# Agent attention block with group norms, depthwise convolution and residual

A Trainium2 kernel in raw Bass, and a series of changes to it. Each change is traced through the code, then its result is given.

The kernel first builds two bias tables in DRAM, then handles one image per pass of `image`: all but the last under `Fori`, the last as straight code. For each image the Tensor engine forms q, v and k by 1x1 convolutions, scores 49 agents per head in four head pairs, sums agent values, then attends 448 positions at a time with a depthwise term and a projection. The Vector engine does statistics, score sums and maxima, the Scalar engine does PSUM copies and exponentials, the GpSimd engine does affines and scaling, and the Sync queue does the loads and stores. Scores, transposes, convolutions and sums each have two PSUM banks, and `R1` is reused for agent scores, query scores and query biases. Order across engines comes only from counting semaphores, whose per-image targets `Count.at` computes from the image index.

## The inputs

The reference program's inputs, by name, type and shape:

~~~text
x: float32 [32, 256, 56, 56]
L0_conv_q_w: float32 [256, 256]
L0_conv_q_gw: float32 [256]
L0_conv_q_gb: float32 [256]
L0_conv_k_w: float32 [256, 256]
L0_conv_k_gw: float32 [256]
L0_conv_k_gb: float32 [256]
L0_conv_v_w: float32 [256, 256]
L0_conv_v_gw: float32 [256]
L0_conv_v_gb: float32 [256]
L0_conv_p_w: float32 [256, 256]
L0_conv_p_gw: float32 [256]
L0_conv_p_gb: float32 [256]
L0_conv_dwc_w: float32 [256, 1, 3, 3]
L0_conv_dwc_b: float32 [256]
L0_conv_an_bias: float32 [8, 49, 7, 7]
L0_conv_na_bias: float32 [8, 49, 7, 7]
L0_conv_ah_bias: float32 [1, 8, 49, 56, 1]
L0_conv_aw_bias: float32 [1, 8, 49, 1, 56]
L0_conv_ha_bias: float32 [1, 8, 56, 1, 49]
L0_conv_wa_bias: float32 [1, 8, 1, 56, 49]
~~~

## The kernel

This version passes the check below.

~~~python
from contextlib import ExitStack
import numpy as np
import concourse.bass as bass
from concourse import mybir
F32 = mybir.dt.float32
ALU = mybir.AluOpType
ACT = mybir.ActivationFunctionType
AX = mybir.AxisListType
P = 128
C = 256
HALVES = C // P
H = W = 56
N = H * W
HEADS = 8
HEAD_DIM = C // HEADS
AGENTS = 49
GRID = 7
CELL = H // GRID
PAIRS = HEADS // 2
PAIR = 2 * AGENTS
HALF_HEADS = HEADS // HALVES
HALF_AGENTS = HALF_HEADS * AGENTS
ALL_AGENTS = HEADS * AGENTS
GROUP = C // 32
SCALE = HEAD_DIM ** -0.5
EPS = 1e-5
RSQRT_GUESS = float(0x5F3759DF)
NEWTON = 3
ROWS = 8
CHUNK = ROWS * W
CHUNKS = H // ROWS
SUB = 112
SUBS = CHUNK // SUB
TILES = N // SUB
PATCHES = C // HEAD_DIM
BASIS_A = GRID * GRID + H
BASIS_B = W
GN_Q, GN_V, GN_K, GN_X, GN_P = range(5)
CV_PER = 2 * CHUNKS
CV_Q, CV_V, CV_K, CV_P = (j * CV_PER for j in range(4))
class Count:
    def __init__(self, sem, per, credit=0, unit=1):
        self.sem, self.per, self.credit, self.unit = sem, per, credit, unit
    def at(self, i, k):
        return i * (self.per * self.unit) + (k * self.unit + self.credit)
def attention_block(nc, B, a):
    ctx = ExitStack()
    with ctx:
        def sb(name, shape, dt=F32):
            return ctx.enter_context(nc.sbuf_tensor("sb_" + name, shape, dt))
        def sem(name):
            return ctx.enter_context(nc.semaphore(name))
        X = sb("x_norm", [P, HALVES, N])
        Q = sb("q", [P, HALVES, N])
        KP = sb("k_then_projection", [P, HALVES, N])
        V = sb("v_padded", [P, HALVES, (H + 2) * W])
        R1 = sb("scores", [P, 2, N])
        R2 = sb("transposed", [P, 2 * PAIRS * CHUNK])
        PT = sb("agent_weights_by_position", [P, 2, SUBS * PAIR])
        VG = sb("v_three_rows", [P, 2, PATCHES // 2, CHUNK])
        B1 = sb("agent_bias", [P, 4, CHUNK])
        Y = sb("attention_out", [P, 2, HALVES, CHUNK])
        XR = sb("x_again", [P, 2, HALVES, CHUNK])
        WT = sb("weights", [P, 4, HALVES, C])
        DW = sb("depthwise_diagonals", [P, PATCHES, 3, HEAD_DIM])
        CONST = sb("constants", [P, 2 * P + HEAD_DIM + 2 * HEAD_DIM])
        PAR = sb("params", [P, 5 * 2 * HALVES + HALVES])
        DWC = sb("depthwise_taps", [P, PATCHES * 3])
        M1 = sb("agents_for_k", [P, HALVES, HALF_AGENTS])
        M2 = sb("agents_for_q", [P, HALVES, HALF_AGENTS])
        AG = sb("pooled_q", [P, HALVES, AGENTS])
        AGV = sb("agent_v", [P, PAIRS, 2 * HEAD_DIM])
        AVS = sb("agent_v_channels", [P, PAIR])
        ST = sb("chunk_stats", [P, HALVES, CHUNKS, 6])
        MV = sb("channel_stats", [P, HALVES, 2])
        SQ = sb("squares", [P, HALVES])
        GS = sb("group_stats", [P, HALVES, 2])
        VAR = sb("group_variance", [P, HALVES])
        RS = sb("group_rsqrt", [P, HALVES])
        HALF_BITS = sb("halved_bits", [P, HALVES], mybir.dt.int32)
        MINUS_HALF = sb("minus_half_variance", [P, HALVES])
        AB = sb("scale_and_shift", [P, 5, 2, HALVES])
        MX = sb("chunk_maxima", [P, CHUNKS])
        MAX = sb("agent_maxima", [P, PAIRS])
        NM = sb("negative_maximum", [P, PAIRS])
        SUMS = sb("agent_sums", [P, PAIRS])
        QM = sb("query_maxima", [P, 2, SUBS * HEADS])
        QS = sb("query_sums", [P, 2, SUBS * HEADS])
        T1 = R1
        T2 = R1[:, 0, :].rearrange("p (s m) -> p s m", s=2)
        B2 = R1[:, 1, :].rearrange("p (s m) -> p s m", s=2)
        VT = R2[0:SUB, :].rearrange("p (n c) -> p n c", c=P)
        P2 = R2[:, :].rearrange("p (s g n) -> p s g n", s=2, g=PAIRS)
        V_IN = V[:, :, W:W + N]
        ident = CONST[:, 0:P]
        group_mean = CONST[:, P:2 * P]
        eye32 = CONST[:, 2 * P:2 * P + HEAD_DIM]
        pair_mask = CONST[:, 2 * P + HEAD_DIM:2 * P + 3 * HEAD_DIM]
        gn_par = PAR[:, 0:20].rearrange("p (n k t) -> p n k t", n=5, k=2)
        dwc_b = PAR[:, 20:22]
        CV = [ctx.enter_context(nc.psum_tensor(f"conv{j}", [P, 512], F32)) for j in range(2)]
        SC = [ctx.enter_context(nc.psum_tensor(f"score{j}", [P, 512], F32)) for j in range(2)]
        TR = [ctx.enter_context(nc.psum_tensor(f"turn{j}", [P, 512], F32)) for j in range(2)]
        YA = [ctx.enter_context(nc.psum_tensor(f"sum{j}", [P, 512], F32)) for j in range(2)]
        MISC = YA[1][:, 256:260]
        AVT = YA[1][0:PAIR, 0:P]
        b1_dram = nc.dram_tensor("agent_bias_table", [PAIRS, CHUNKS, PAIR, CHUNK], F32, kind="Internal").ap()
        b2_dram = nc.dram_tensor("query_bias_table", [CHUNKS, SUB, SUBS * ALL_AGENTS], F32, kind="Internal").ap()
        x_v = a["x"].rearrange("b (t p) n -> b p t n", p=P)
        out_v = a["out"].rearrange("b (t p) n -> b p t n", p=P)
        waited = sem("waited")
        s_const = sem("consts_loaded")
        s_zero = sem("zeroed")
        s_dwb = sem("depthwise_built")
        s_bmm = sem("bias_matmul")
        s_bev = sem("bias_copied")
        s_b1_out = [sem(f"agent_bias_stored{j}") for j in range(2)]
        s_b2_out = [sem(f"query_bias_stored{j}") for j in range(2)]
        x_loaded = Count(sem("x_loaded"), 2 * CHUNKS, unit=16)
        gn_mv = Count(sem("gn_channel_stats_ready"), 5, 1)
        gn_mm = Count(sem("gn_group_stats_ready"), 5, 1)
        gn_read = Count(sem("gn_group_stats_read"), 5, 1)
        gn_ab = Count(sem("gn_scale_shift_ready"), 5, 1)
        x_norm = Count(sem("x_normalised"), HALVES, 0)
        v_norm = Count(sem("v_normalised"), HALVES, 0)
        cv_full = Count(sem("conv_bank_full"), 4 * CV_PER)
        cv_free = Count(sem("conv_bank_read"), 4 * CV_PER, 2)
        sc_full = Count(sem("score_bank_full"), PAIRS * CHUNKS + TILES)
        sc_free = Count(sem("score_bank_read"), PAIRS * CHUNKS + TILES, 2)
        tr_full = Count(sem("turn_bank_full"), 2 * CHUNKS + 2 * PAIRS * CHUNKS)
        tr_free = Count(sem("turn_bank_read"), 2 * CHUNKS + 2 * PAIRS * CHUNKS, 2)
        m2_ready = Count(sem("agents_for_q_ready"), 1)
        m1_ready = Count(sem("agents_for_k_ready"), 1)
        b1_loaded = [Count(sem(f"agent_bias_loaded{j}"), PAIRS * CHUNKS // 4, unit=16) for j in range(4)]
        b2_loaded = [Count(sem(f"query_bias_loaded{j}"), (CHUNKS + 1 - j) // 2, unit=16) for j in range(2)]
        nmx = Count(sem("agent_maximum_ready"), PAIRS)
        exp1 = Count(sem("agent_weights_ready"), PAIRS)
        pt_read = Count(sem("agent_weights_tile_read"), PAIRS * CHUNKS, 2)
        avs = Count(sem("agent_v_copied"), PAIRS)
        avt = Count(sem("agent_v_turned"), PAIRS)
        agv = Count(sem("agent_v_ready"), PAIRS)
        q_max = Count(sem("query_maxima_ready"), CHUNKS)
        q_sub = Count(sem("query_scores_shifted"), CHUNKS)
        q_exp = Count(sem("query_weights_ready"), CHUNKS)
        q_sum = Count(sem("query_sums_ready"), CHUNKS)
        q_mul = Count(sem("query_weights_scaled"), CHUNKS)
        dw_done = Count(sem("depthwise_done"), 2 * CHUNKS, 2)
        vg_loaded = [Count(sem(f"v_rows_loaded{j}"), CHUNKS, unit=16 * 12) for j in range(2)]
        y_full = Count(sem("attention_out_summed"), 2 * CHUNKS)
        y_free = Count(sem("attention_out_copied"), 2 * CHUNKS, 2)
        xr_loaded = [Count(sem(f"x_again_loaded{j}"), (CHUNKS + 1 - j) // 2, unit=16) for j in range(2)]
        p_affine = Count(sem("projection_normalised"), CHUNKS)
        res_done = Count(sem("residual_added"), CHUNKS, 1)
        stored = Count(sem("out_stored"), CHUNKS, unit=16)
        kp_free = Count(sem("projection_stored"), 1, 1)
        step = Count(sem("vector_step"), STEPS)
        def wait(eng, count, i, k, alone=False):
            eng.wait_ge(count.sem, count.at(i, k))
            if alone and not isinstance(i, int):
                eng.sem_inc(waited, 1)
        tables_stored = [(s_b1_out[j], 16 * (PAIRS // 2)) for j in range(2)]
        tables_stored += [(s_b2_out[j], 16 * ((CHUNKS + 1 - j) // 2)) for j in range(2)]
        block = ctx.enter_context(nc.Block())
        @block.sync
        def _(sp):
            for dst, src in ((WT[:, :, :, :], a["weights"].rearrange("p (j k o) -> p j k o", j=4, k=HALVES)),
                             (CONST[:, :], a["constants"]), (PAR[:, :], a["params"]),
                             (DWC[0:96, :], a["taps"]),
                             (Q[0:BASIS_A, 0, :], a["basis"][0:BASIS_A, :]),
                             (Q[0:BASIS_B, 1, :], a["basis"][BASIS_A:, :]),
                             (KP[0:BASIS_A, 0, 0:2 * ALL_AGENTS], a["bias_coefs"][0:BASIS_A, :]),
                             (KP[0:BASIS_B, 1, 0:2 * ALL_AGENTS], a["bias_coefs"][BASIS_A:, :])):
                sp.dma_start(dst, src).then_inc(s_const, 16)
            def load_x(i, c):
                for t in range(HALVES):
                    n = slice(c * CHUNK, (c + 1) * CHUNK)
                    sp.dma_start(X[:, t, n], x_v[i][:, t, n]).then_inc(x_loaded.sem, 16)
            for c in range(CHUNKS):
                load_x(0, c)
            sp.wait_ge(s_zero, 7)
            for p in range(PAIRS):
                sp.wait_ge(s_bev, CHUNKS * (p + 1))
                sp.dma_start(b1_dram[p].rearrange("c r n -> r c n"),
                             R1[0:PAIR, p % 2, :].rearrange("r (c n) -> r c n", c=CHUNKS)).then_inc(s_b1_out[p % 2], 16)
            for c in range(CHUNKS):
                sp.wait_ge(s_bev, PAIRS * CHUNKS + SUBS * (c + 1))
                sp.dma_start(b2_dram[c], R2[0:SUB, (c % 2) * 1792:(c % 2) * 1792 + SUBS * ALL_AGENTS]).then_inc(
                    s_b2_out[c % 2], 16)
            for s, n in tables_stored:
                sp.wait_ge(s, n)
            def image(i, prefetch):
                def rows(c):
                    for t in range(HALVES):
                        n = 2 * c + t
                        if c == 0:
                            wait(sp, v_norm, i, t + 1, alone=True)
                        wait(sp, dw_done, i, n + 1 - 2, alone=True)
                        for s in range(3):
                            for q in range(4):
                                sp.dma_start(VG[32 * s:32 * s + 32, t, q, :],
                                             V[32 * q:32 * q + 32, t, (ROWS * c + s) * W:(ROWS * c + s) * W + CHUNK]
                                             ).then_inc(vg_loaded[t].sem, 16)
                for n in range(PAIRS * CHUNKS):
                    p, c = n // CHUNKS, n % CHUNKS
                    if n >= 4:
                        wait(sp, sc_free, i, n - 4 + 1, alone=True)
                    sp.dma_start(B1[0:PAIR, n % 4, :], b1_dram[p, c]).then_inc(b1_loaded[n % 4].sem, 16)
                    if n == 6:
                        rows(0)
                    if prefetch and n == 8:
                        wait(sp, cv_full, i, CV_P, alone=True)
                    if prefetch and 8 <= n < 8 + CHUNKS:
                        load_x(i + 1, n - 8)
                for c in range(CHUNKS):
                    if c == 0:
                        wait(sp, tr_full, i, TR_P2, alone=True)
                    if c >= 2:
                        wait(sp, sc_free, i, PAIRS * CHUNKS + SUBS * (c - 1), alone=True)
                    sp.dma_start(B2[0:SUB, c % 2, :], b2_dram[c]).then_inc(b2_loaded[c % 2].sem, 16)
                    if c:
                        rows(c)
                for c in range(CHUNKS):
                    wait(sp, res_done, i, c + 1 - 2 if c >= 2 else 0, alone=True)
                    sp.dma_start(XR[:, c % 2, :, :], x_v[i][:, :, c * CHUNK:(c + 1) * CHUNK]).then_inc(
                        xr_loaded[c % 2].sem, 16)
                    if c >= 1:
                        store(i, c - 1)
                store(i, CHUNKS - 1)
                wait(sp, stored, i, CHUNKS, alone=True)
                sp.sem_inc(kp_free.sem, 1)
            def store(i, c):
                wait(sp, res_done, i, c + 1, alone=True)
                sp.dma_start(out_v[i][:, :, c * CHUNK:(c + 1) * CHUNK], KP[:, :, c * CHUNK:(c + 1) * CHUNK]).then_inc(
                    stored.sem, 16)
            if B > 1:
                with sp.Fori(0, B - 1) as i:
                    image(i, True)
            image(B - 1, False)
        @block.gpsimd
        def _(pool):
            pool.sem_inc(kp_free.sem, 1)
            def norm_x(i, n):
                for t in range(HALVES):
                    if t == 0:
                        wait(pool, gn_ab, i, n, alone=True)
                    pool.tensor_scalar(X[:, t, :], X[:, t, :], AB[:, GN_X, 0, t:t + 1], AB[:, GN_X, 1, t:t + 1],
                                       ALU.mult, ALU.add).then_inc(x_norm.sem, 1)
            norm_x(0, 0)
            def image(i, prefetch):
                for t in range(HALVES):
                    if t == 0:
                        wait(pool, gn_ab, i, 1 + GN_V, alone=True)
                    v_in = V_IN[:, t, :]
                    pool.tensor_scalar(v_in, v_in, AB[:, GN_V, 0, t:t + 1], AB[:, GN_V, 1, t:t + 1],
                                       ALU.mult, ALU.add).then_inc(v_norm.sem, 1)
                def shift(c):
                    t2 = T2[0:SUB, c % 2, :].rearrange("p (m a) -> p m a", a=AGENTS)
                    wait(pool, q_max, i, c + 1)
                    pool.tensor_tensor(t2, t2, QM[0:SUB, c % 2, :].unsqueeze(2).broadcast_to([SUB, SUBS * HEADS, AGENTS]),
                                       ALU.subtract).then_inc(q_sub.sem, 1)
                def scale(c):
                    t2 = T2[0:SUB, c % 2, :].rearrange("p (m a) -> p m a", a=AGENTS)
                    wait(pool, q_sum, i, c + 1)
                    pool.tensor_tensor(t2, t2, QS[0:SUB, c % 2, :].unsqueeze(2).broadcast_to([SUB, SUBS * HEADS, AGENTS]),
                                       ALU.mult).then_inc(q_mul.sem, 1)
                shift(0)
                for c in range(CHUNKS):
                    scale(c)
                    if c + 1 < CHUNKS:
                        shift(c + 1)
                    if c == 0 and prefetch:
                        norm_x(i, 1 + GN_X)
                for c in range(CHUNKS):
                    wait(pool, p_affine, i, c + 1)
                    wait(pool, xr_loaded[c % 2], i, c // 2 + 1)
                    kp = KP[:, :, c * CHUNK:(c + 1) * CHUNK]
                    pool.tensor_tensor(kp, kp, XR[:, c % 2, :, :], ALU.add).then_inc(res_done.sem, 1)
            if B > 1:
                with pool.Fori(0, B - 1) as i:
                    image(i, True)
            image(B - 1, False)
        @block.scalar
        def _(act):
            for s, credit in ((cv_free.sem, 2), (tr_free.sem, 2), (y_free.sem, 2)):
                act.sem_inc(s, credit)
            act.wait_ge(s_zero, 7)
            for n in range(PAIRS * CHUNKS + TILES):
                act.wait_ge(s_bmm, n + 1)
                if n < PAIRS * CHUNKS:
                    p, c = n // CHUNKS, n % CHUNKS
                    if p >= 2 and c == 0:
                        act.wait_ge(s_b1_out[p % 2], 16 * (p // 2))
                    act.copy(R1[0:PAIR, p % 2, c * CHUNK:(c + 1) * CHUNK], SC[n % 2][0:PAIR, 0:CHUNK]).then_inc(s_bev, 1)
                else:
                    c, s = (n - PAIRS * CHUNKS) // SUBS, n % SUBS
                    if c >= 2 and s == 0:
                        act.wait_ge(s_b2_out[c % 2], 16 * (c // 2))
                    at = (c % 2) * 1792 + s * ALL_AGENTS
                    act.copy(R2[0:SUB, at:at + ALL_AGENTS], SC[n % 2][0:SUB, 0:ALL_AGENTS]).then_inc(s_bev, 1)
            for s, n in tables_stored:
                act.wait_ge(s, n)
            def image(i, prefetch):
                def conv_out(first, dst):
                    for c in range(CHUNKS):
                        for t in range(HALVES):
                            n = first + 2 * c + t
                            wait(act, cv_full, i, n + 1)
                            act.copy(dst[:, t, c * CHUNK:(c + 1) * CHUNK], CV[n % 2][:, 0:CHUNK]).then_inc(cv_free.sem, 1)
                def turned(n, dst):
                    wait(act, tr_full, i, n + 1)
                    act.copy(dst, TR[n % 2][0:dst.shape[0], 0:dst.shape[1] * dst.shape[2]].rearrange(
                        "p (u m) -> p u m", u=dst.shape[1])).then_inc(tr_free.sem, 1)
                conv_out(CV_Q, Q)
                conv_out(CV_V, V_IN)
                wait(act, kp_free, i, 0)
                conv_out(CV_K, KP)
                def vt(t):
                    if t:
                        wait(act, pt_read, i, 2 * CHUNKS)
                    for u in range(CHUNKS):
                        turned(TR_VT[t] + u, VT[:, SUBS * u:SUBS * (u + 1), :])
                def weights(p):
                    wait(act, nmx, i, p + 1)
                    act.activation(T1[0:PAIR, p % 2, :], T1[0:PAIR, p % 2, :], ACT.Exp, bias=NM[0:PAIR, p:p + 1],
                                   accum_out=SUMS[0:PAIR, p:p + 1]).then_inc(exp1.sem, 1)
                vt(0)
                weights(0)
                for p in range(PAIRS):
                    if p + 1 < PAIRS:
                        weights(p + 1)
                    for u in range(CHUNKS):
                        wait(act, pt_read, i, CHUNKS * p + u + 1 - 2)
                        turned(TR_PT[p] + u, PT[0:SUB, (CHUNKS * p + u) % 2, :].rearrange("p (u m) -> p u m", u=SUBS))
                    wait(act, pt_read, i, CHUNKS * (p + 1))
                    act.copy(AVS[:, :], YA[0][:, 0:PAIR]).then_inc(avs.sem, 1)
                    if p == 1:
                        vt(1)
                def query_weights(c):
                    wait(act, q_sub, i, c + 1)
                    act.activation(T2[0:SUB, c % 2, :], T2[0:SUB, c % 2, :], ACT.Exp).then_inc(q_exp.sem, 1)
                def projection_out(c):
                    for t in range(HALVES):
                        n = CV_P + 2 * c + t
                        wait(act, cv_full, i, n + 1)
                        act.copy(KP[:, t, c * CHUNK:(c + 1) * CHUNK], CV[n % 2][:, 0:CHUNK]).then_inc(cv_free.sem, 1)
                query_weights(0)
                for c in range(CHUNKS):
                    if c >= 2:
                        wait(act, y_full, i, 2 * (c - 1))
                    for p in range(PAIRS):
                        n = TR_P2 + PAIRS * c + p
                        wait(act, tr_full, i, n + 1)
                        act.copy(P2[0:PAIR, c % 2, p, :], TR[n % 2][0:PAIR, 0:CHUNK]).then_inc(tr_free.sem, 1)
                    for t in range(HALVES):
                        wait(act, y_full, i, 2 * c + t + 1)
                        if t == 0 and c >= 2:
                            wait(act, cv_full, i, CV_P + 2 * (c - 1))
                        act.activation(Y[:, c % 2, t, :], YA[t][:, 0:CHUNK], ACT.Identity,
                                       bias=dwc_b[:, t:t + 1]).then_inc(y_free.sem, 1)
                    if c:
                        projection_out(c - 1)
                    if c + 1 < CHUNKS:
                        query_weights(c + 1)
                projection_out(CHUNKS - 1)
                wait(act, gn_ab, i, 1 + (GN_P if prefetch else GN_X))
                for c in range(CHUNKS):
                    for t in range(HALVES):
                        kp = KP[:, t, c * CHUNK:(c + 1) * CHUNK]
                        last = act.activation(kp, kp, ACT.Identity, bias=AB[:, GN_P, 1, t:t + 1],
                                              scale=AB[:, GN_P, 0, t:t + 1])
                    last.then_inc(p_affine.sem, 1)
            if B > 1:
                with act.Fori(0, B - 1) as i:
                    image(i, True)
            image(B - 1, False)
        @block.vector
        def _(dve):
            for s, credit in ((sc_free.sem, 2), (res_done.sem, 1)):
                dve.sem_inc(s, credit)
            for n, z in enumerate((V[:, :, :], DW[:, :, :, :], M1[:, :, :], M2[:, :, :], AGV[:, :, :], VG[:, :, :, :])):
                dve.memset(z, 0.0).then_inc(s_zero, 1)
            dve.memset(R2[:, :], 0.0).then_inc(s_zero, 1)
            dve.wait_ge(s_zero, 7)
            dve.wait_ge(s_const, 16 * 8)
            for g in range(PATCHES):
                for dx in range(3):
                    last = dve.tensor_scalar(DW[0:96, g, dx, :], eye32[0:96, :], DWC[0:96, g * 3 + dx:g * 3 + dx + 1],
                                             None, ALU.mult)
            last.then_inc(s_dwb, 1)
            taken = [0]
            def chain(i, ins):
                taken[0] += 1
                ins.then_inc(step.sem, 1)
                wait(dve, step, i, taken[0], alone=True)
            def norm_coefs(i, which, k, before):
                chain(i, before)
                for t in range(HALVES):
                    last = dve.bn_aggr(MV[:, t, :], ST[:, t, :, :].rearrange("p c s -> p (c s)"))
                chain(i, last)
                chain(i, dve.tensor_tensor(SQ[:, :], MV[:, :, 0], MV[:, :, 0], ALU.mult))
                dve.tensor_tensor(MV[:, :, 1], MV[:, :, 1], SQ[:, :], ALU.add).then_inc(gn_mv.sem, 1)
                wait(dve, gn_mm, i, k, alone=True)
                chain(i, dve.tensor_copy(GS[:, :, :], MISC.rearrange("p (t k) -> p t k", t=HALVES)))
                chain(i, dve.tensor_tensor(SQ[:, :], GS[:, :, 0], GS[:, :, 0], ALU.mult))
                dve.tensor_tensor(VAR[:, :], GS[:, :, 1], SQ[:, :], ALU.subtract).then_inc(gn_read.sem, 1)
                wait(dve, gn_read, i, k, alone=True)
                chain(i, dve.tensor_scalar(VAR[:, :], VAR[:, :], 0.0, EPS, ALU.max, ALU.add))
                dve.tensor_scalar(MINUS_HALF[:, :], VAR[:, :], -0.5, None, ALU.mult)
                chain(i, dve.tensor_scalar(HALF_BITS[:, :], VAR[:, :].bitcast(mybir.dt.int32), 1, None,
                                           ALU.logical_shift_right))
                chain(i, dve.tensor_scalar(RS[:, :].bitcast(mybir.dt.int32), HALF_BITS[:, :], -1.0, RSQRT_GUESS,
                                           ALU.mult, ALU.add))
                for _ in range(NEWTON):
                    chain(i, dve.tensor_tensor(SQ[:, :], RS[:, :], RS[:, :], ALU.mult))
                    chain(i, dve.tensor_tensor(SQ[:, :], SQ[:, :], MINUS_HALF[:, :], ALU.mult))
                    chain(i, dve.scalar_tensor_tensor(out=RS[:, :], in0=SQ[:, :], scalar=1.5, in1=RS[:, :],
                                                      op0=ALU.add, op1=ALU.mult))
                if which == GN_X:
                    chain(i, dve.tensor_copy(AB[:, which, 0, :], RS[:, :]))
                else:
                    chain(i, dve.tensor_tensor(AB[:, which, 0, :], RS[:, :], gn_par[:, which, 0, :], ALU.mult))
                chain(i, dve.tensor_tensor(SQ[:, :], GS[:, :, 0], AB[:, which, 0, :], ALU.mult))
                if which == GN_X:
                    dve.tensor_scalar(AB[:, which, 1, :], SQ[:, :], -1.0, None, ALU.mult).then_inc(gn_ab.sem, 1)
                else:
                    dve.tensor_tensor(AB[:, which, 1, :], gn_par[:, which, 1, :], SQ[:, :], ALU.subtract).then_inc(
                        gn_ab.sem, 1)
            def x_stats(i, k):
                for t in range(HALVES):
                    for c in range(CHUNKS):
                        last = dve.bn_stats(ST[:, t, c, :], X[:, t, c * CHUNK:(c + 1) * CHUNK])
                return last
            def conv_stats(i, first, src):
                for c in range(CHUNKS):
                    for t in range(HALVES):
                        wait(dve, cv_free, i, first + 2 * c + t + 1)
                        last = dve.bn_stats(ST[:, t, c, :], src[:, t, c * CHUNK:(c + 1) * CHUNK])
                return last
            wait(dve, x_loaded, 0, 2 * CHUNKS)
            norm_coefs(0, GN_X, 0, x_stats(0, 0))
            first_steps = taken[0]
            def image(i, prefetch):
                taken[0] = first_steps
                norm_coefs(i, GN_Q, 1 + GN_Q, conv_stats(i, CV_Q, Q))
                wait(dve, gn_ab, i, 1 + GN_Q)
                for t in range(HALVES):
                    last = dve.tensor_scalar(Q[:, t, :], Q[:, t, :], AB[:, GN_Q, 0, t:t + 1], AB[:, GN_Q, 1, t:t + 1],
                                             ALU.mult, ALU.add)
                chain(i, last)
                for t in range(HALVES):
                    last = dve.tensor_reduce(
                        AG[:, t, :].rearrange("p (y x) -> p y x", x=GRID),
                        Q[:, t, :].rearrange("p (y r x s) -> p y x r s", y=GRID, r=CELL, x=GRID), AX.XY, ALU.add)
                chain(i, last)
                for h in range(HALF_HEADS):
                    rows = slice(HEAD_DIM * h, HEAD_DIM * (h + 1))
                    last = dve.tensor_scalar(M2[rows, :, AGENTS * h:AGENTS * (h + 1)], AG[rows, :, :],
                                             SCALE / CELL ** 2, None, ALU.mult)
                last.then_inc(m2_ready.sem, 1)
                norm_coefs(i, GN_V, 1 + GN_V, conv_stats(i, CV_V, V_IN))
                norm_coefs(i, GN_K, 1 + GN_K, conv_stats(i, CV_K, KP))
                wait(dve, gn_ab, i, 1 + GN_K)
                for t in range(HALVES):
                    last = dve.tensor_scalar(M1[:, t, :], M2[:, t, :], AB[:, GN_K, 0, t:t + 1], None, ALU.mult)
                last.then_inc(m1_ready.sem, 1)
                def agent_scores(p):
                    for c in range(CHUNKS):
                        n = CHUNKS * p + c
                        wait(dve, sc_full, i, n + 1, alone=True)
                        wait(dve, b1_loaded[n % 4], i, n // 4 + 1, alone=True)
                        if c == 0 and p >= 2:
                            wait(dve, pt_read, i, CHUNKS * (p - 1), alone=True)
                        last = dve.tensor_tensor_reduce(
                            T1[0:PAIR, p % 2, c * CHUNK:(c + 1) * CHUNK], SC[n % 2][0:PAIR, 0:CHUNK],
                            B1[0:PAIR, n % 4, :], 1.0, -3.0e38, ALU.add, ALU.max, MX[0:PAIR, c:c + 1])
                        last.then_inc(sc_free.sem, 1)
                    wait(dve, sc_free, i, CHUNKS * (p + 1))
                    chain(i, dve.tensor_reduce(MAX[0:PAIR, p:p + 1], MX[0:PAIR, :], AX.X, ALU.max))
                    dve.tensor_scalar(NM[0:PAIR, p:p + 1], MAX[0:PAIR, p:p + 1], -1.0, None, ALU.mult).then_inc(
                        nmx.sem, 1)
                def agent_values(p):
                    wait(dve, avt, i, p + 1)
                    chain(i, dve.reciprocal(SUMS[0:PAIR, p:p + 1], SUMS[0:PAIR, p:p + 1]))
                    at = 2 * HEAD_DIM * (p % 2)
                    dve.scalar_tensor_tensor(out=AGV[0:PAIR, p, :], in0=AVT[:, at:at + 2 * HEAD_DIM],
                                             scalar=SUMS[0:PAIR, p:p + 1], in1=pair_mask[0:PAIR, :],
                                             op0=ALU.mult, op1=ALU.mult).then_inc(agv.sem, 1)
                def query_scores(c):
                    for s in range(SUBS):
                        n = PAIRS * CHUNKS + SUBS * c + s
                        wait(dve, sc_full, i, n + 1)
                        if s == 0:
                            if c == 0:
                                wait(dve, pt_read, i, 3 * CHUNKS)
                            if c >= 2:
                                wait(dve, tr_full, i, TR_P2 + PAIRS * (c - 1))
                            wait(dve, b2_loaded[c % 2], i, c // 2 + 1)
                        m = slice(s * ALL_AGENTS, (s + 1) * ALL_AGENTS)
                        last = dve.tensor_tensor(T2[0:SUB, c % 2, m], SC[n % 2][0:SUB, 0:ALL_AGENTS],
                                                 B2[0:SUB, c % 2, m], ALU.add)
                        last.then_inc(sc_free.sem, 1)
                    wait(dve, sc_free, i, PAIRS * CHUNKS + SUBS * (c + 1))
                    dve.tensor_reduce(QM[0:SUB, c % 2, :], T2[0:SUB, c % 2, :].rearrange("p (m a) -> p m a", a=AGENTS),
                                      AX.X, ALU.max).then_inc(q_max.sem, 1)
                def query_sums(c):
                    wait(dve, q_exp, i, c + 1)
                    chain(i, dve.tensor_reduce(QS[0:SUB, c % 2, :],
                                               T2[0:SUB, c % 2, :].rearrange("p (m a) -> p m a", a=AGENTS),
                                               AX.X, ALU.add))
                    dve.reciprocal(QS[0:SUB, c % 2, :], QS[0:SUB, c % 2, :]).then_inc(q_sum.sem, 1)
                agent_scores(0)
                agent_scores(1)
                agent_scores(2)
                agent_values(0)
                agent_scores(3)
                agent_values(1)
                agent_values(2)
                query_scores(0)
                agent_values(3)
                if prefetch:
                    wait(dve, x_loaded, i + 1, 2 * CHUNKS)
                    norm_coefs(i, GN_X, 1 + GN_X, x_stats(i, 1 + GN_X))
                for c in range(CHUNKS):
                    query_sums(c)
                    if c + 1 < CHUNKS:
                        query_scores(c + 1)
                    if c:
                        for t in range(HALVES):
                            wait(dve, cv_free, i, CV_P + 2 * (c - 1) + t + 1)
                            dve.bn_stats(ST[:, t, c - 1, :], KP[:, t, (c - 1) * CHUNK:c * CHUNK])
                for t in range(HALVES):
                    wait(dve, cv_free, i, CV_P + 2 * (CHUNKS - 1) + t + 1)
                    last = dve.bn_stats(ST[:, t, CHUNKS - 1, :], KP[:, t, (CHUNKS - 1) * CHUNK:])
                norm_coefs(i, GN_P, 1 + (GN_P if prefetch else GN_X), last)
                if prefetch:
                    assert taken[0] - first_steps == STEPS, taken[0] - first_steps
            if B > 1:
                with dve.Fori(0, B - 1) as i:
                    image(i, True)
            image(B - 1, False)
        @block.tensor
        def _(pe):
            for s, credit in ((dw_done.sem, 2), (pt_read.sem, 2)):
                pe.sem_inc(s, credit)
            pe.wait_ge(s_const, 16 * 8)
            for n in range(PAIRS * CHUNKS + TILES):
                if n >= 2:
                    pe.wait_ge(s_bev, n - 1)
                if n < PAIRS * CHUNKS:
                    p, c = n // CHUNKS, n % CHUNKS
                    for half, k in ((0, BASIS_A), (1, BASIS_B)):
                        last = pe.matmul(SC[n % 2][0:PAIR, 0:CHUNK], KP[0:k, half, PAIR * p:PAIR * (p + 1)],
                                         Q[0:k, half, c * CHUNK:(c + 1) * CHUNK], start=(half == 0), stop=(half == 1))
                else:
                    u = n - PAIRS * CHUNKS
                    for half, k in ((0, BASIS_A), (1, BASIS_B)):
                        last = pe.matmul(SC[n % 2][0:SUB, 0:ALL_AGENTS], Q[0:k, half, SUB * u:SUB * (u + 1)],
                                         KP[0:k, half, ALL_AGENTS:2 * ALL_AGENTS], start=(half == 0), stop=(half == 1))
                last.then_inc(s_bmm, 1)
            def group_stats(i, k):
                wait(pe, gn_mv, i, k)
                pe.matmul(MISC, group_mean, MV[:, :, :].rearrange("p t k -> p (t k)"), start=True, stop=True).then_inc(
                    gn_mm.sem, 1)
            pe.wait_ge(s_dwb, 1)
            group_stats(0, 0)
            def image(i, prefetch):
                def conv(first, j, c, rhs, signal=None):
                    for t in range(HALVES):
                        n = first + 2 * c + t
                        wait(pe, cv_free, i, n + 1 - 2)
                        for k in range(HALVES):
                            last = pe.matmul(CV[n % 2][:, 0:CHUNK], WT[:, j, k, t * P:(t + 1) * P], rhs(c, k),
                                             start=(k == 0), stop=(k == HALVES - 1))
                        last.then_inc(cv_full.sem, 1)
                x_in = lambda c, k: X[:, k, c * CHUNK:(c + 1) * CHUNK]
                wait(pe, x_norm, i, 2)
                for c in range(CHUNKS):
                    conv(CV_Q, 0, c, x_in)
                for c in range(CHUNKS):
                    conv(CV_V, 1, c, x_in)
                    if c == 3:
                        group_stats(i, 1 + GN_Q)
                for c in range(CHUNKS):
                    conv(CV_K, 2, c, x_in)
                    if c == 3:
                        group_stats(i, 1 + GN_V)
                def turn_v(t):
                    for u in range(CHUNKS):
                        n = TR_VT[t] + u
                        wait(pe, tr_free, i, n + 1 - 2)
                        for s in range(SUBS):
                            v = V_IN[:, t, SUB * (SUBS * u + s):SUB * (SUBS * u + s + 1)]
                            last = pe.transpose(TR[n % 2][0:SUB, s * P:(s + 1) * P], v, ident)
                        last.then_inc(tr_full.sem, 1)
                wait(pe, v_norm, i, 2)
                turn_v(0)
                group_stats(i, 1 + GN_K)
                def agent_scores(p):
                    for c in range(CHUNKS):
                        n = CHUNKS * p + c
                        wait(pe, sc_free, i, n + 1 - 2)
                        pe.matmul(SC[n % 2][0:PAIR, 0:CHUNK], M1[:, p // 2, PAIR * (p % 2):PAIR * (p % 2 + 1)],
                                  KP[:, p // 2, c * CHUNK:(c + 1) * CHUNK], start=True, stop=True).then_inc(sc_full.sem, 1)
                def agent_sum(p, c):
                    wait(pe, tr_free, i, TR_PT[p] + c + 1)
                    for s in range(SUBS):
                        u = SUBS * c + s
                        last = pe.matmul(YA[0][:, 0:PAIR], VT[:, u, :],
                                         PT[0:SUB, (CHUNKS * p + c) % 2, PAIR * s:PAIR * (s + 1)],
                                         start=(u == 0), stop=(u == TILES - 1))
                    last.then_inc(pt_read.sem, 1)
                def agent_out(p):
                    wait(pe, exp1, i, p + 1)
                    if p:
                        wait(pe, avs, i, p)
                    for c in range(CHUNKS):
                        n = TR_PT[p] + c
                        wait(pe, tr_free, i, n + 1 - 2)
                        for s in range(SUBS):
                            u = SUBS * c + s
                            last = pe.transpose(TR[n % 2][0:SUB, PAIR * s:PAIR * (s + 1)],
                                                T1[0:PAIR, p % 2, SUB * u:SUB * (u + 1)], ident[0:PAIR, 0:PAIR])
                        last.then_inc(tr_full.sem, 1)
                        if c:
                            agent_sum(p, c - 1)
                    agent_sum(p, CHUNKS - 1)
                def turn_agent_v(p):
                    wait(pe, avs, i, p + 1)
                    if p:
                        wait(pe, agv, i, p)
                    pe.transpose(AVT, AVS[:, :], ident).then_inc(avt.sem, 1)
                def query_scores(c):
                    for s in range(SUBS):
                        u = SUBS * c + s
                        n = PAIRS * CHUNKS + u
                        wait(pe, sc_free, i, n + 1 - 2)
                        for t in range(HALVES):
                            last = pe.matmul(SC[n % 2][0:SUB, HALF_AGENTS * t:HALF_AGENTS * (t + 1)],
                                             Q[:, t, SUB * u:SUB * (u + 1)], M2[:, t, :], start=True, stop=True)
                        last.then_inc(sc_full.sem, 1)
                wait(pe, m1_ready, i, 1)
                agent_scores(0)
                agent_scores(1)
                agent_out(0)
                agent_scores(2)
                turn_agent_v(0)
                agent_out(1)
                turn_v(1)
                agent_scores(3)
                turn_agent_v(1)
                agent_out(2)
                turn_agent_v(2)
                agent_out(3)
                query_scores(0)
                turn_agent_v(3)
                wait(pe, agv, i, PAIRS)
                if prefetch:
                    group_stats(i, 1 + GN_X)
                    wait(pe, gn_read, i, 1 + GN_X)
                def depthwise(c, t):
                    wait(pe, vg_loaded[t], i, c + 1)
                    wait(pe, y_free, i, 2 * c + t + 1 - 2)
                    for dx, to, of in ((1, 0, 0), (0, 1, 0), (2, 0, 1)):
                        w = W if dx == 1 else W - 1
                        for q in range(4):
                            out = YA[t][32 * q:32 * (q + 1), 0:CHUNK].rearrange("p (h w) -> p h w", w=W)[:, :, to:to + w]
                            rows = VG[:, t, q, :].rearrange("p (h w) -> p h w", w=W)[:, :, of:of + w]
                            last = pe.matmul(out, DW[:, 4 * t + q, dx, :], rows, start=(dx == 1), stop=False,
                                             skip_group_check=True)
                    last.then_inc(dw_done.sem, 1)
                def turn_query(c):
                    wait(pe, q_mul, i, c + 1)
                    for p in range(PAIRS):
                        n = TR_P2 + PAIRS * c + p
                        wait(pe, tr_free, i, n + 1 - 2)
                        for s in range(SUBS):
                            m = s * ALL_AGENTS + PAIR * p
                            last = pe.transpose(TR[n % 2][0:PAIR, SUB * s:SUB * (s + 1)],
                                                T2[0:SUB, c % 2, m:m + PAIR], ident[0:SUB, 0:SUB])
                        last.then_inc(tr_full.sem, 1)
                def attend(c):
                    for t in range(HALVES):
                        wait(pe, tr_free, i, TR_P2 + PAIRS * c + 2 * t + 2)
                        for g in range(2):
                            last = pe.matmul(YA[t][64 * g:64 * (g + 1), 0:CHUNK], AGV[:, 2 * t + g, :],
                                             P2[:, c % 2, 2 * t + g, :], start=False, stop=True, skip_group_check=True)
                        last.then_inc(y_full.sem, 1)
                def project(c):
                    wait(pe, y_free, i, 2 * (c + 1))
                    conv(CV_P, 3, c, lambda c, k: Y[:, c % 2, k, :])
                for c in range(CHUNKS):
                    if c + 1 < CHUNKS:
                        query_scores(c + 1)
                    for t in range(HALVES):
                        depthwise(c, t)
                    turn_query(c)
                    attend(c)
                    if c:
                        project(c - 1)
                project(CHUNKS - 1)
                group_stats(i, 1 + (GN_P if prefetch else GN_X))
            if B > 1:
                with pe.Fori(0, B - 1) as i:
                    image(i, True)
            image(B - 1, False)
TR_VT = [0, CHUNKS + 2 * CHUNKS]
TR_PT = [CHUNKS, 2 * CHUNKS, 4 * CHUNKS, 5 * CHUNKS]
TR_P2 = 6 * CHUNKS
STEPS = 5 * (7 + 3 + 3 * NEWTON) + 2 + PAIRS * 2 + CHUNKS
def layouts(x, p):
    B = x.shape[0]
    at = lambda n: np.asarray(p[f"L0_conv_{n}"])
    by_half = lambda v: v.reshape(HALVES, P).T
    weights = np.stack([at(f"{n}_w").T.reshape(HALVES, P, C) for n in "qvkp"])
    params = [by_half(at(f"{n}_g{k}")) for n in "qvk" for k in "wb"]
    params += [np.zeros((P, 2 * HALVES), np.float32)]
    params += [by_half(at(f"p_g{k}")) for k in "wb"] + [by_half(at("dwc_b"))]
    taps = at("dwc_w").reshape(PATCHES, HEAD_DIM, 3, 3).transpose(2, 1, 0, 3)
    coefs = np.concatenate([
        np.concatenate([at("an_bias").reshape(ALL_AGENTS, GRID * GRID).T, at("ah_bias").reshape(ALL_AGENTS, H).T,
                        at("aw_bias").reshape(ALL_AGENTS, W).T]),
        np.concatenate([at("na_bias").reshape(ALL_AGENTS, GRID * GRID).T,
                        at("ha_bias").reshape(HEADS, H, AGENTS).transpose(1, 0, 2).reshape(H, ALL_AGENTS),
                        at("wa_bias").reshape(HEADS, W, AGENTS).transpose(1, 0, 2).reshape(W, ALL_AGENTS)])], axis=1)
    where = (np.arange(H) + 0.5) / CELL - 0.5
    line = np.maximum(0, 1 - np.abs(where[None, :] - np.arange(GRID)[:, None]))
    line /= line.sum(0)
    grid = np.einsum("iy,jx->ijyx", line, line).reshape(GRID * GRID, N)
    ys = np.repeat(np.eye(H), W, axis=1)
    xs = np.tile(np.eye(W), (1, H))
    same_group = np.kron(np.eye(P // GROUP), np.ones((GROUP, GROUP))) / GROUP
    heads = np.zeros((P, 2 * HEAD_DIM))
    heads[:PAIR] = np.kron(np.eye(2), np.ones((AGENTS, HEAD_DIM)))
    constants = np.concatenate([np.eye(P), same_group, np.tile(np.eye(HEAD_DIM), (P // HEAD_DIM, 1)), heads], axis=1)
    return {
        "x": np.asarray(x).reshape(B, C, N),
        "weights": np.ascontiguousarray(weights.transpose(2, 0, 1, 3).reshape(P, 4 * HALVES * C)),
        "params": np.ascontiguousarray(np.concatenate(params, axis=1)),
        "taps": np.ascontiguousarray(taps.reshape(3 * HEAD_DIM, PATCHES * 3)),
        "bias_coefs": np.ascontiguousarray(coefs),
        "basis": np.concatenate([grid, ys, xs]).astype(np.float32),
        "constants": constants.astype(np.float32),
    }
def kernel(x, **params):
    import concourse.bacc as bacc
    from concourse.bass_utils import run_bass_kernel_spmd
    B = x.shape[0]
    arrays = layouts(x, params)
    nc = bacc.Bacc("TRN2", target_bir_lowering=False, num_devices=1)
    dram = {n: nc.dram_tensor(n, v.shape, F32, kind="ExternalInput").ap() for n, v in arrays.items()}
    dram["out"] = nc.dram_tensor("out", (B, C, N), F32, kind="ExternalOutput").ap()
    attention_block(nc, B, dram)
    r = run_bass_kernel_spmd(nc, [arrays], core_ids=[0])
    return r.results[0]["out"].reshape(B, C, H, W)
~~~

## The check

Each version is built for the chip and then run in the instruction-level simulator with its race detector on. The run must end, and the outputs must be finite and agree with the reference within bounds. A version can fail by a data race (a PSUM bank conflict among them), a semaphore race, a deadlock, NaN or inf, wrong values, a read of memory that it has not written, or a refusal by the build. The simulator fills memory that was never written with NaN and refuses most reads of bytes that still belong to an earlier tile.

## Change 1, to the kernel above

~~~diff
--- before.py
+++ after.py
@@ -32,6 +32,8 @@
 SUB = 112
 SUBS = CHUNK // SUB
 TILES = N // SUB
+PW = W + 2
+SHIFTED = ROWS * PW
 PATCHES = C // HEAD_DIM
 BASIS_A = GRID * GRID + H
 BASIS_B = W
@@ -53,7 +55,7 @@
         X = sb("x_norm", [P, HALVES, N])
         Q = sb("q", [P, HALVES, N])
         KP = sb("k_then_projection", [P, HALVES, N])
-        V = sb("v_padded", [P, HALVES, (H + 2) * W])
+        V = sb("v_padded", [P, HALVES, PW * PW])
         R1 = sb("scores", [P, 2, N])
         R2 = sb("transposed", [P, 2 * PAIRS * CHUNK])
         PT = sb("agent_weights_by_position", [P, 2, SUBS * PAIR])
@@ -466,10 +468,10 @@
                 def agent_scores(p):
                     for c in range(CHUNKS):
                         n = CHUNKS * p + c
-                        wait(dve, sc_full, i, n + 1, alone=True)
+                        wait(dve, sc_full, i, n + 1)
+                        if c == 0 and p >= 2:
+                            wait(dve, pt_read, i, CHUNKS * (p - 1))
                         wait(dve, b1_loaded[n % 4], i, n // 4 + 1, alone=True)
-                        if c == 0 and p >= 2:
-                            wait(dve, pt_read, i, CHUNKS * (p - 1), alone=True)
                         last = dve.tensor_tensor_reduce(
                             T1[0:PAIR, p % 2, c * CHUNK:(c + 1) * CHUNK], SC[n % 2][0:PAIR, 0:CHUNK],
                             B1[0:PAIR, n % 4, :], 1.0, -3.0e38, ALU.add, ALU.max, MX[0:PAIR, c:c + 1])
@@ -514,8 +516,8 @@
                 agent_values(0)
                 agent_scores(3)
                 agent_values(1)
+                query_scores(0)
                 agent_values(2)
-                query_scores(0)
                 agent_values(3)
                 if prefetch:
                     wait(dve, x_loaded, i + 1, 2 * CHUNKS)
~~~

The change widens `V` to `PW * PW` columns per half, drops `alone` from two Vector waits in `agent_scores` and puts the second of them, on `pt_read`, ahead of `b1_loaded`, and moves the Vector engine's `query_scores(0)` ahead of `agent_values(2)`. Two things are to be checked: whether the Tensor engine reaches `query_scores(0)` without needing `agv` from `agent_values(2)`, and whether every use of the wider `V` still addresses the intended rows.

On the Tensor queue `turn_agent_v(2)` and `agent_out(3)` stand before `query_scores(0)`. `turn_agent_v(2)` waits for `agv` 2, given by `agent_values(0)` and `agent_values(1)`; `agent_out(3)` waits for `exp1` 4 and `avs` 3, both from the Scalar engine. The first wait for `agv` 3 is in `turn_agent_v(3)`, behind `query_scores(0)`. Its four tiles need 27, 28, 29 and 30 bank reads: `agent_scores` supplies 28, and the Vector engine's `query_scores(0)` supplies the others. `b2_loaded` needs `tr_full` 42, completed by `agent_out(3)`. No count rests on `agent_values(2)`.

A half of `V` now has 3364 columns. `V_IN` still covers 56 to 3192 and the row step is still 56; the last row load, c = 6 and s = 2, covers 2800 to 3248. The last 116 columns are zeroed and never read. All listed buffers take about 199 KB per partition, below the 208 KiB that the Trainium skill's SBUF page calls usable.

The three waits in `agent_scores` all still precede `tensor_tensor_reduce`, so their order and the dropped `waited` increments remove no dependency.

Verdict: it passes the check.

Result: the version passed the check.

## Change 2, to the kernel above

~~~diff
--- before.py
+++ after.py
@@ -108,7 +108,7 @@
         b2_dram = nc.dram_tensor("query_bias_table", [CHUNKS, SUB, SUBS * ALL_AGENTS], F32, kind="Internal").ap()
         x_v = a["x"].rearrange("b (t p) n -> b p t n", p=P)
         out_v = a["out"].rearrange("b (t p) n -> b p t n", p=P)
-        waited = sem("waited")
+        started = sem("started")
         s_const = sem("consts_loaded")
         s_zero = sem("zeroed")
         s_dwb = sem("depthwise_built")
@@ -155,9 +155,11 @@
         kp_free = Count(sem("projection_stored"), 1, 1)
         step = Count(sem("vector_step"), STEPS)
         def wait(eng, count, i, k, alone=False):
-            eng.wait_ge(count.sem, count.at(i, k))
-            if alone and not isinstance(i, int):
-                eng.sem_inc(waited, 1)
+            value = count.at(i, k)
+            if alone and not isinstance(value, int):
+                value = eng.snap(value)
+                eng.wait_ge(started, 1)
+            eng.wait_ge(count.sem, value)
         tables_stored = [(s_b1_out[j], 16 * (PAIRS // 2)) for j in range(2)]
         tables_stored += [(s_b2_out[j], 16 * ((CHUNKS + 1 - j) // 2)) for j in range(2)]
         block = ctx.enter_context(nc.Block())
@@ -238,7 +240,8 @@
             image(B - 1, False)
         @block.gpsimd
         def _(pool):
-            pool.sem_inc(kp_free.sem, 1)
+            for s, credit in ((started, 1), (kp_free.sem, 1)):
+                pool.sem_inc(s, credit)
             def norm_x(i, n):
                 for t in range(HALVES):
                     if t == 0:
~~~

The change replaces the `waited` increment after a lone wait by a snapped wait value and a wait on a new semaphore `started`, which the GpSimd queue raises once. Two things are to be checked: whether `started` reaches 1 before any engine must pass a wait on it, and whether each snapped value in `wait` equals `count.at(i, k)` for the current image.

`pool.sem_inc(s, credit)` for `started` is the first instruction of the GpSimd block, ahead of `norm_x(0, 0)` and of every wait there. No line lowers `started`, and each waiter asks only for 1, so one increment serves all of them. The waits on it exist only where `count.at(i, k)` is not an integer, that is inside `Fori`; `norm_x(0, 0)` passes i = 0 and emits none. Raising `started` depends on no other engine, so each engine's wait on it is met.

`at` returns `i * (self.per * self.unit) + (k * self.unit + self.credit)`. `wait` is called within the loop body, so the snap is taken on each trip from that trip's `i`, and the next counted wait on the same engine uses it. For `dw_done`, with 14 per image and credit 2, the target for n = 2 is 14i + 3: one depthwise result of this image. For `step` it is 112i + `taken[0]`, and `taken[0]` restarts at 19.

No line waited on `waited`, so its removal takes away no order.

Verdict: it passes the check.

Result: the version passed the check.

## Change 3, on top of change 2

~~~diff
--- before.py
+++ after.py
@@ -155,11 +155,9 @@
         kp_free = Count(sem("projection_stored"), 1, 1)
         step = Count(sem("vector_step"), STEPS)
         def wait(eng, count, i, k, alone=False):
-            value = count.at(i, k)
-            if alone and not isinstance(value, int):
-                value = eng.snap(value)
+            eng.wait_ge(count.sem, count.at(i, k))
+            if alone:
                 eng.wait_ge(started, 1)
-            eng.wait_ge(count.sem, value)
         tables_stored = [(s_b1_out[j], 16 * (PAIRS // 2)) for j in range(2)]
         tables_stored += [(s_b2_out[j], 16 * ((CHUNKS + 1 - j) // 2)) for j in range(2)]
         block = ctx.enter_context(nc.Block())
@@ -469,10 +467,10 @@
                 def agent_scores(p):
                     for c in range(CHUNKS):
                         n = CHUNKS * p + c
-                        wait(dve, sc_full, i, n + 1, alone=True)
+                        wait(dve, sc_full, i, n + 1)
+                        if c == 0 and p >= 2:
+                            wait(dve, pt_read, i, CHUNKS * (p - 1))
                         wait(dve, b1_loaded[n % 4], i, n // 4 + 1, alone=True)
-                        if c == 0 and p >= 2:
-                            wait(dve, pt_read, i, CHUNKS * (p - 1), alone=True)
                         last = dve.tensor_tensor_reduce(
                             T1[0:PAIR, p % 2, c * CHUNK:(c + 1) * CHUNK], SC[n % 2][0:PAIR, 0:CHUNK],
                             B1[0:PAIR, n % 4, :], 1.0, -3.0e38, ALU.add, ALU.max, MX[0:PAIR, c:c + 1])
@@ -517,8 +515,8 @@
                 agent_values(0)
                 agent_scores(3)
                 agent_values(1)
+                query_scores(0)
                 agent_values(2)
-                query_scores(0)
                 agent_values(3)
                 if prefetch:
                     wait(dve, x_loaded, i + 1, 2 * CHUNKS)
@@ -652,9 +650,9 @@
                 agent_scores(3)
                 turn_agent_v(1)
                 agent_out(2)
+                query_scores(0)
                 turn_agent_v(2)
                 agent_out(3)
-                query_scores(0)
                 turn_agent_v(3)
                 wait(pe, agv, i, PAIRS)
                 if prefetch:
~~~

The change drops the snap in `wait`, places the `started` wait after the counted one, reorders waits in `agent_scores`, and issues `query_scores(0)` earlier on the Vector and Tensor engines. Two things are to be checked: whether each counted wait still holds its engine without the snap, and whether the Tensor engine's `query_scores(0)` gets all its `sc_free` counts without needing `agent_out(3)`.

`eng.wait_ge(count.sem, count.at(i, k))` takes the same sum from the same `i`, within the body of the same trip. The wait on `started` follows it on the same queue, and the GpSimd block raises `started` before its own first wait. Each counted wait therefore still holds its engine.

The Tensor queue now runs `query_scores(0)` between `agent_out(2)` and `agent_out(3)`. Counting within one image and leaving credits aside, its tiles n = 28 and 29 need 27 and 28 reads in `sc_free`, which the 28 reads of `agent_scores` meet. Tile 30 needs 29. That read belongs to the Vector engine's `query_scores(0)`, at s = 0, where `pt_read` 21 is met and `b2_loaded[0]` is awaited.

The Sync queue issues that load after `wait(sp, tr_full, i, TR_P2, alone=True)`, with `TR_P2` 42. Two turns of `V` and three pairs have given 14 + 21 = 35; the last seven come from `agent_out(3)`, queued behind tile 30. The Tensor engine waits for the Vector engine, which waits for the load, which waits for the Tensor engine: nothing moves.

Verdict: it deadlocks.

Result: the version deadlocked.

~~~text
DeadlockException: Deadlock detected!
simulate(): machine quiescent with 29 timeline(s) still parked — deadlock:
  core 0 I-1038: parked on SemWait { wait: SyncWait { sync_type: semaphore, id: 137, ant_name: Some("query_maxima_ready"), wait_mode: sem_ge_reg, wait_value: None, wait_reg: Some("Pool_tmp_1035") }, receive_overhead_ns: 35 }
  core 0 I-1040: parked on DeviceAcquire { device: Engine { engine: Pool, component: WAIT_STAGE }, role: OTHER, parts: DeviceParts { mask: 65535, mode: 0 } }
  core 0 I-1042: parked on DeviceAcquire { device: Engine { engine: Pool, component: WAIT_STAGE }, role: OTHER, parts: DeviceParts { mask: 65535, mode: 0 } }
[cut]
~~~

## Change 4, on top of change 2

~~~diff
--- before.py
+++ after.py
@@ -155,11 +155,9 @@
         kp_free = Count(sem("projection_stored"), 1, 1)
         step = Count(sem("vector_step"), STEPS)
         def wait(eng, count, i, k, alone=False):
-            value = count.at(i, k)
-            if alone and not isinstance(value, int):
-                value = eng.snap(value)
+            eng.wait_ge(count.sem, count.at(i, k))
+            if alone:
                 eng.wait_ge(started, 1)
-            eng.wait_ge(count.sem, value)
         tables_stored = [(s_b1_out[j], 16 * (PAIRS // 2)) for j in range(2)]
         tables_stored += [(s_b2_out[j], 16 * ((CHUNKS + 1 - j) // 2)) for j in range(2)]
         block = ctx.enter_context(nc.Block())
@@ -469,10 +467,10 @@
                 def agent_scores(p):
                     for c in range(CHUNKS):
                         n = CHUNKS * p + c
-                        wait(dve, sc_full, i, n + 1, alone=True)
+                        wait(dve, sc_full, i, n + 1)
+                        if c == 0 and p >= 2:
+                            wait(dve, pt_read, i, CHUNKS * (p - 1))
                         wait(dve, b1_loaded[n % 4], i, n // 4 + 1, alone=True)
-                        if c == 0 and p >= 2:
-                            wait(dve, pt_read, i, CHUNKS * (p - 1), alone=True)
                         last = dve.tensor_tensor_reduce(
                             T1[0:PAIR, p % 2, c * CHUNK:(c + 1) * CHUNK], SC[n % 2][0:PAIR, 0:CHUNK],
                             B1[0:PAIR, n % 4, :], 1.0, -3.0e38, ALU.add, ALU.max, MX[0:PAIR, c:c + 1])
@@ -517,8 +515,8 @@
                 agent_values(0)
                 agent_scores(3)
                 agent_values(1)
+                query_scores(0)
                 agent_values(2)
-                query_scores(0)
                 agent_values(3)
                 if prefetch:
                     wait(dve, x_loaded, i + 1, 2 * CHUNKS)
~~~

The change drops the snap in `wait`, places the `started` wait after the counted one, reorders waits in `agent_scores`, and moves the Vector engine's `query_scores(0)` ahead of `agent_values(2)`. Two things are to be checked: whether the `b2_loaded` and `sc_full` counts that `query_scores(0)` awaits arrive without `agv` from `agent_values(2)`, and whether each counted wait still holds its engine without the snap.

`query_scores(0)` on the Vector engine awaits `sc_full` 29 to 32 and one load counted by `b2_loaded[0]`. The Tensor queue still holds `turn_agent_v(2)`, `agent_out(3)`, `query_scores(0)`, `turn_agent_v(3)` in that order. `turn_agent_v(2)` asks for `agv` 2, which `agent_values(0)` and `agent_values(1)` gave. `agent_out(3)` brings `tr_full` from 35 to 42, the `TR_P2` at which the Sync queue issues the load. Tiles 28 and 29 need 27 and 28 reads in `sc_free`, all from `agent_scores`; tiles 30 and 31 need reads that the waiting loop itself makes. The first user of `agv` 3 is `turn_agent_v(3)`, after those tiles, so `agent_values(2)` is not needed before then.

Without the snap, `eng.wait_ge(count.sem, count.at(i, k))` compares with the same expression of the current `i`, and the wait on `started` comes after it on the same queue. `started` is raised at the head of the GpSimd block, before that queue's first wait. In `agent_scores` all three counted waits still precede `tensor_tensor_reduce`, whatever their order.

Verdict: it passes the check.

Result: the version passed the check.

## Change 5, on top of change 2

~~~diff
--- before.py
+++ after.py
@@ -240,8 +240,7 @@
             image(B - 1, False)
         @block.gpsimd
         def _(pool):
-            for s, credit in ((started, 1), (kp_free.sem, 1)):
-                pool.sem_inc(s, credit)
+            pool.sem_inc(kp_free.sem, 1)
             def norm_x(i, n):
                 for t in range(HALVES):
                     if t == 0:
~~~

The change removes the GpSimd queue's increment of `started` and leaves its increment of `kp_free`. Two things are to be checked: whether every `eng.wait_ge(started, 1)` that `wait` emits can still be satisfied, and whether `kp_free` still has the credit that the Scalar engine's first wait on it needs.

`started` was raised by one line only, in the GpSimd block's credit loop, and that line is gone. `wait` still emits `eng.wait_ge(started, 1)` for every lone wait whose target is not an integer, which covers the lone waits under `Fori`. Work ahead of the loop passes i = 0 and gets by. With B = 32 here, three queues then stop for good: GpSimd before `gn_ab` for `GN_V`, Sync before its fifth `B1` load, at n = 4, and Vector at the first `chain` of `norm_coefs` for `GN_Q`.

`pool.sem_inc(kp_free.sem, 1)` is now the block's first instruction, and `wait(act, kp_free, i, 0)` asks for 1 on the first image. That credit is present.

The stopped Vector engine has raised `gn_mv` once, in the norm before the loop. The Tensor engine fills 14 banks for q and 8 for v, then `group_stats(i, 1 + GN_Q)` needs `gn_mv` 2 and parks. The Scalar engine copies 22 banks and waits for the 23rd in `cv_full`. All five engines stand still.

Verdict: it deadlocks.

Result: the version deadlocked.

~~~text
DeadlockException: Deadlock detected!
simulate(): machine quiescent with 10 timeline(s) still parked — deadlock:
  The program has branches, so an instruction said to be still to come may never run.
  Core 0: PL is stuck at I-6926 (FusedRegOps, just before kernel.py:256): started (Sem100) is 0 and must be >= 1. Nothing found on this core adds to it.
  Core 0: DVE is stuck at I-6938 (FusedRegOps, just before kernel.py:400): started (Sem100) is 0 and must be >= 1. Nothing found on this core adds to it.
  Core 0: SP is stuck at I-6899 (FusedRegOps, just before kernel.py:209): started (Sem100) is 0 and must be >= 1. Nothing found on this core adds to it.
[cut]
~~~

## Change 6, on top of change 1

~~~diff
--- before.py
+++ after.py
@@ -468,10 +468,10 @@
                 def agent_scores(p):
                     for c in range(CHUNKS):
                         n = CHUNKS * p + c
-                        wait(dve, sc_full, i, n + 1)
+                        wait(dve, sc_full, i, n + 1, alone=True)
+                        wait(dve, b1_loaded[n % 4], i, n // 4 + 1, alone=True)
                         if c == 0 and p >= 2:
-                            wait(dve, pt_read, i, CHUNKS * (p - 1))
-                        wait(dve, b1_loaded[n % 4], i, n // 4 + 1, alone=True)
+                            wait(dve, pt_read, i, CHUNKS * (p - 1), alone=True)
                         last = dve.tensor_tensor_reduce(
                             T1[0:PAIR, p % 2, c * CHUNK:(c + 1) * CHUNK], SC[n % 2][0:PAIR, 0:CHUNK],
                             B1[0:PAIR, n % 4, :], 1.0, -3.0e38, ALU.add, ALU.max, MX[0:PAIR, c:c + 1])
@@ -516,8 +516,8 @@
                 agent_values(0)
                 agent_scores(3)
                 agent_values(1)
+                agent_values(2)
                 query_scores(0)
-                agent_values(2)
                 agent_values(3)
                 if prefetch:
                     wait(dve, x_loaded, i + 1, 2 * CHUNKS)
~~~

The change makes the Vector waits in `agent_scores` lone again, with `b1_loaded` before `pt_read`, and puts `agent_values(2)` back ahead of `query_scores(0)`, leaving `V` at its wider size. Two things are to be checked: whether `T1` is overwritten only after the `pt_read` count that frees it, and whether `avt` for `agent_values(2)` arrives without needing the Vector engine's `query_scores(0)`.

`tensor_tensor_reduce` writes `T1[0:PAIR, p % 2, ...]`, a slot that held pair p - 2. Its last readers are the transposes of `agent_out(p - 2)`. At c = 0 and p >= 2 the Vector queue passes `sc_full`, `b1_loaded` and `pt_read` before that write, now in this order. The `pt_read` target is 7(p - 1) beyond its credit of 2: 7 sums for p = 2, 14 for p = 3. Each sum follows its chunk's transposes on the Tensor queue, and the Trainium skill's TensorE page says that matmuls complete in program order. The slot is therefore free when it is written, and the order of the three waits does not matter.

`agent_values(2)` asks for `avt` 3, raised by `turn_agent_v(2)`. That needs `agv` 2, from the two earlier `agent_values`, and `avs` 3, from the Scalar engine after `agent_out(2)` brings `pt_read` to 21 beyond its credit. On the Tensor queue it stands before `agent_out(3)` and `query_scores(0)`, so no count from the Vector engine's `query_scores(0)` is involved.

The wide `V` still ends its row loads at column 3248 of 3364.

Verdict: it passes the check.

Result: the version passed the check.

## Change 7, on top of change 1

~~~diff
--- before.py
+++ after.py
@@ -32,8 +32,6 @@
 SUB = 112
 SUBS = CHUNK // SUB
 TILES = N // SUB
-PW = W + 2
-SHIFTED = ROWS * PW
 PATCHES = C // HEAD_DIM
 BASIS_A = GRID * GRID + H
 BASIS_B = W
@@ -55,7 +53,7 @@
         X = sb("x_norm", [P, HALVES, N])
         Q = sb("q", [P, HALVES, N])
         KP = sb("k_then_projection", [P, HALVES, N])
-        V = sb("v_padded", [P, HALVES, PW * PW])
+        V = sb("v_padded", [P, HALVES, (H + 2) * W])
         R1 = sb("scores", [P, 2, N])
         R2 = sb("transposed", [P, 2 * PAIRS * CHUNK])
         PT = sb("agent_weights_by_position", [P, 2, SUBS * PAIR])
@@ -516,8 +514,8 @@
                 agent_values(0)
                 agent_scores(3)
                 agent_values(1)
+                agent_values(2)
                 query_scores(0)
-                agent_values(2)
                 agent_values(3)
                 if prefetch:
                     wait(dve, x_loaded, i + 1, 2 * CHUNKS)
~~~

The change returns `V` to `(H + 2) * W` columns per half, removes `PW` and `SHIFTED`, and puts the Vector engine's `agent_values(2)` back ahead of `query_scores(0)`. Two things are to be checked: whether every access to `V`, including the last row load into `VG`, stays inside the narrower buffer, and whether `agent_values(2)` can finish before `query_scores(0)` frees any score bank.

A half of `V` is again 58 x 56 = 3248 columns. `V_IN` spans 56 to 3192, which leaves one zeroed row of 56 at each end. The row loads take `(ROWS * c + s) * W` plus 448 columns; at c = 6 and s = 2 that is 2800 to 3248, ending exactly at the buffer's end. The convolution copies, the GpSimd affine and `turn_v` go through `V_IN`, and `PW` and `SHIFTED` are read by no remaining line. Every access is inside.

`agent_values(2)` waits for `avt` 3, from `turn_agent_v(2)`, whose transpose writes `AVT` in `YA[1]` and takes no score bank. Ahead of it on the Tensor queue, `agent_scores(3)` needs at most 26 bank reads, and the Vector engine's four `agent_scores` supply 28. The waits of `turn_agent_v(2)` itself are `avs` 3, from the Scalar engine after `agent_out(2)`, and `agv` 2, from `agent_values(0)` and `agent_values(1)`. Nothing there needs a bank freed by `query_scores(0)`, which on the Tensor queue comes only after `agent_out(3)`.

Verdict: it passes the check.

Result: the version passed the check.
